# Expansion stages: the reciprocal-deviation split moves from one whole-length pass to per-chunk pieces inside the vector engine's loop, with the ScalarE Exp cut in two

A Trainium2 kernel in raw Bass, reviewed for correctness before it was run.

## The reference

~~~python
import numpy as np
import jax
import jax.numpy as jnp
def _softmax(x, axis=-1):
    return jax.nn.softmax(x, axis=axis)
def _gelu(x):
    return jax.nn.gelu(x, approximate=True)
def _silu(x):
    return jax.nn.silu(x)
def _sigmoid(x):
    return jax.nn.sigmoid(x)
def _layernorm(x, axis=-1, eps=1e-05):
    m = jnp.mean(x, axis=axis, keepdims=True)
    v = jnp.var(x, axis=axis, keepdims=True)
    return (x - m) / jnp.sqrt(v + eps)
def _scatter_add(tgt, idx, src, axis=0):
    return tgt.at[idx].add(src)
def _segment_sum(src, seg, n):
    return jax.ops.segment_sum(src, seg, n)
kernel_name = 'mk_vit_tower_d1_tok_img768_r4_95c473'
def setup_inputs(seed: int=0):
    np.random.seed(seed)
    _w = jnp.asarray
    def _rec_inputs():
        import jax
        import jax.numpy as jnp
        _rk = jax.random.key(seed)
        x = -0.00016672 + 0.999947 * jax.random.normal(jax.random.fold_in(_rk, 1), (64, 3, 96, 96), jnp.float32)
        return x
    x = _rec_inputs()
    def _L0_tok_setup():
        import jax, jax.numpy as jnp
        import numpy as np
        PATCH = 16
        def _patchify(x):
            B, C, H, W = x.shape
            Hp, Wp = (H // PATCH, W // PATCH)
            x = x.reshape(B, C, Hp, PATCH, Wp, PATCH)
            x = x.transpose(0, 2, 4, 1, 3, 5)
            return x.reshape(B, Hp * Wp, C * PATCH * PATCH)
        key = jax.random.key(seed)
        k1, k2, k3 = jax.random.split(key, 3)
        B, C, H, W = (64, 3, 96, 96)
        feat = 192
        in_dim = C * PATCH * PATCH
        x = jax.random.normal(k1, (B, C, H, W), dtype=jnp.float32)
        bound = 1.0 / np.sqrt(in_dim)
        W_proj = jax.random.uniform(k2, (feat, in_dim), minval=-bound, maxval=bound, dtype=jnp.float32)
        b_proj = jax.random.uniform(k3, (feat,), minval=-bound, maxval=bound, dtype=jnp.float32)
        return {'x': x, 'W_proj': W_proj, 'b_proj': b_proj}
    _L0_tok_all = _L0_tok_setup()
    _L0_tok_in = {k: v for k, v in _L0_tok_all.items() if k in ('W_proj', 'b_proj')}
    del _L0_tok_all
    def _L0_attn_setup():
        import jax, jax.numpy as jnp
        import numpy as np
        import math
        B, N, DIM = (8, 1024, 192)
        H, D = (12, 64)
        STAGES = 3
        LN_EPS = 1e-05
        def _ln(x, g, b):
            mu = jnp.mean(x, axis=-1, keepdims=True)
            var = jnp.mean(jnp.square(x - mu), axis=-1, keepdims=True)
            return (x - mu) * jax.lax.rsqrt(var + LN_EPS) * g + b
        def _mlp(x, W, b, g, be):
            return jax.nn.gelu(_ln(x @ W + b, g, be), approximate=False)
        key = jax.random.key(seed)
        ks = jax.random.split(key, 16)
        s = lambda i, shape, sc: jax.random.normal(ks[i], shape, jnp.float32) * sc
        return {'x': s(0, (B, N, DIM), 1.0), 'Wq': s(1, (DIM, H * D), DIM ** (-0.5)), 'Wk': s(2, (DIM, H * D), DIM ** (-0.5)), 'Wv': s(3, (DIM, H * D), DIM ** (-0.5)), 'pool_W': s(4, (STAGES, D, D), D ** (-0.5)), 'pool_b': jnp.zeros((STAGES, D), jnp.float32), 'pool_g': jnp.ones((STAGES, D), jnp.float32), 'pool_be': jnp.zeros((STAGES, D), jnp.float32), 'exp_W': s(5, (STAGES, D, D), D ** (-0.5)), 'exp_b': jnp.zeros((STAGES, D), jnp.float32), 'exp_g': jnp.ones((STAGES, D), jnp.float32), 'exp_be': jnp.zeros((STAGES, D), jnp.float32), 'Wo': s(6, (H * D, DIM), (H * D) ** (-0.5)), 'bo': jnp.zeros((DIM,), jnp.float32)}
    _L0_attn_all = _L0_attn_setup()
    _L0_attn_in = {k: v for k, v in _L0_attn_all.items() if k in ('Wq', 'Wk', 'Wv', 'pool_W', 'pool_b', 'pool_g', 'pool_be', 'exp_W', 'exp_b', 'exp_g', 'exp_be', 'Wo', 'bo')}
    del _L0_attn_all
    def _L0_ffn_setup():
        import jax, jax.numpy as jnp
        import numpy as np
        D = 192
        I = 768
        E = 8
        K = 2
        LIMIT = 10.0
        VOCAB = 8192
        def _expert(xf, W1, W2, W3):
            gate = jnp.minimum(xf @ W1, LIMIT)
            up = jnp.clip(xf @ W3, -LIMIT, LIMIT)
            return jax.nn.silu(gate) * up @ W2
        key = jax.random.key(seed)
        ks = jax.random.split(key, 10)
        s = 0.02
        return {'x': jax.random.normal(ks[0], (1, 512, D), dtype=jnp.float32), 'input_ids': jax.random.randint(ks[1], (1, 512), 0, VOCAB, dtype=jnp.int64), 'gate_w': jax.random.normal(ks[2], (D, E), dtype=jnp.float32) * s, 'gate_bias': jnp.zeros((E,), dtype=jnp.float32), 'w1': jax.random.normal(ks[3], (E, D, I), dtype=jnp.float32) * s, 'w2': jax.random.normal(ks[4], (E, I, D), dtype=jnp.float32) * s, 'w3': jax.random.normal(ks[5], (E, D, I), dtype=jnp.float32) * s, 'w1s': jax.random.normal(ks[6], (D, I), dtype=jnp.float32) * s, 'w2s': jax.random.normal(ks[7], (I, D), dtype=jnp.float32) * s, 'w3s': jax.random.normal(ks[8], (D, I), dtype=jnp.float32) * s}
    _L0_ffn_all = _L0_ffn_setup()
    _L0_ffn_in = {k: v for k, v in _L0_ffn_all.items() if k in ('input_ids', 'gate_w', 'gate_bias', 'w1', 'w2', 'w3', 'w1s', 'w2s', 'w3s')}
    del _L0_ffn_all
    return {'x': x, 'L0_tok_W_proj': _L0_tok_in['W_proj'], 'L0_tok_b_proj': _L0_tok_in['b_proj'], 'L0_attn_Wq': _L0_attn_in['Wq'], 'L0_attn_Wk': _L0_attn_in['Wk'], 'L0_attn_Wv': _L0_attn_in['Wv'], 'L0_attn_pool_W': _L0_attn_in['pool_W'], 'L0_attn_pool_b': _L0_attn_in['pool_b'], 'L0_attn_pool_g': _L0_attn_in['pool_g'], 'L0_attn_pool_be': _L0_attn_in['pool_be'], 'L0_attn_exp_W': _L0_attn_in['exp_W'], 'L0_attn_exp_b': _L0_attn_in['exp_b'], 'L0_attn_exp_g': _L0_attn_in['exp_g'], 'L0_attn_exp_be': _L0_attn_in['exp_be'], 'L0_attn_Wo': _L0_attn_in['Wo'], 'L0_attn_bo': _L0_attn_in['bo'], 'L0_ffn_input_ids': _L0_ffn_in['input_ids'], 'L0_ffn_gate_w': _L0_ffn_in['gate_w'], 'L0_ffn_gate_bias': _L0_ffn_in['gate_bias'], 'L0_ffn_w1': _L0_ffn_in['w1'], 'L0_ffn_w2': _L0_ffn_in['w2'], 'L0_ffn_w3': _L0_ffn_in['w3'], 'L0_ffn_w1s': _L0_ffn_in['w1s'], 'L0_ffn_w2s': _L0_ffn_in['w2s'], 'L0_ffn_w3s': _L0_ffn_in['w3s']}
def reference(x, L0_tok_W_proj, L0_tok_b_proj, L0_attn_Wq, L0_attn_Wk, L0_attn_Wv, L0_attn_pool_W, L0_attn_pool_b, L0_attn_pool_g, L0_attn_pool_be, L0_attn_exp_W, L0_attn_exp_b, L0_attn_exp_g, L0_attn_exp_be, L0_attn_Wo, L0_attn_bo, L0_ffn_input_ids, L0_ffn_gate_w, L0_ffn_gate_bias, L0_ffn_w1, L0_ffn_w2, L0_ffn_w3, L0_ffn_w1s, L0_ffn_w2s, L0_ffn_w3s):
    import jax
    import jax.numpy as jnp
    def _L0_tok_ref(x, W_proj, b_proj):
        import jax, jax.numpy as jnp
        import numpy as np
        PATCH = 16
        def _patchify(x):
            B, C, H, W = x.shape
            Hp, Wp = (H // PATCH, W // PATCH)
            x = x.reshape(B, C, Hp, PATCH, Wp, PATCH)
            x = x.transpose(0, 2, 4, 1, 3, 5)
            return x.reshape(B, Hp * Wp, C * PATCH * PATCH)
        patches = _patchify(x)
        return jnp.einsum('bnk,fk->bnf', patches, W_proj) + b_proj
    def _L0_attn_ref(x, Wq, Wk, Wv, pool_W, pool_b, pool_g, pool_be, exp_W, exp_b, exp_g, exp_be, Wo, bo):
        import jax, jax.numpy as jnp
        import numpy as np
        import math
        B, N, DIM = (8, 1024, 192)
        H, D = (12, 64)
        STAGES = 3
        LN_EPS = 1e-05
        def _ln(x, g, b):
            mu = jnp.mean(x, axis=-1, keepdims=True)
            var = jnp.mean(jnp.square(x - mu), axis=-1, keepdims=True)
            return (x - mu) * jax.lax.rsqrt(var + LN_EPS) * g + b
        def _mlp(x, W, b, g, be):
            return jax.nn.gelu(_ln(x @ W + b, g, be), approximate=False)
        b, n, _ = x.shape
        def heads(y):
            return y.reshape(b, n, H, D).transpose(0, 2, 1, 3)
        q = heads(x @ Wq)
        k = heads(x @ Wk)
        v = heads(x @ Wv)
        fmap = lambda t: jax.nn.elu(t) + 1.0
        q = fmap(q)
        k = fmap(k)
        kc, vc = (k, v)
        for i in range(STAGES):
            s = kc.shape[2]
            if s > 1:
                pad = -s % 2
                if pad:
                    kc = jnp.pad(kc, ((0, 0), (0, 0), (0, pad), (0, 0)))
                    vc = jnp.pad(vc, ((0, 0), (0, 0), (0, pad), (0, 0)))
                kc = kc.reshape(b, H, -1, 2, D).mean(axis=3)
                kc = _mlp(kc, pool_W[i], pool_b[i], pool_g[i], pool_be[i])
                vc = vc.reshape(b, H, -1, 2, D).mean(axis=3)
        kc = kc / math.sqrt(kc.shape[2])
        kv = jnp.einsum('bhnd,bhne->bhde', kc, vc)
        out = jnp.einsum('bhnd,bhde->bhne', q, kv)
        k_sum = kc.sum(axis=2, keepdims=True)
        q_k_sum = jnp.sum(q * k_sum, axis=-1, keepdims=True)
        out = out / (q_k_sum + 1e-06)
        for i in reversed(range(STAGES)):
            out = _mlp(out, exp_W[i], exp_b[i], exp_g[i], exp_be[i])
        out = out.transpose(0, 2, 1, 3).reshape(b, n, H * D)
        return out @ Wo + bo
    def _L0_ffn_ref(x, input_ids, gate_w, gate_bias, w1, w2, w3, w1s, w2s, w3s):
        import jax, jax.numpy as jnp
        import numpy as np
        D = 192
        I = 768
        E = 8
        K = 2
        LIMIT = 10.0
        VOCAB = 8192
        def _expert(xf, W1, W2, W3):
            gate = jnp.minimum(xf @ W1, LIMIT)
            up = jnp.clip(xf @ W3, -LIMIT, LIMIT)
            return jax.nn.silu(gate) * up @ W2
        B, T, _ = x.shape
        flat = x.reshape(-1, D)
        N = flat.shape[0]
        scores = jnp.sqrt(jax.nn.softplus(flat @ gate_w))
        routed_scores = scores + gate_bias
        _, indices = jax.lax.top_k(routed_scores, K)
        weights = jnp.take_along_axis(scores, indices, axis=1)
        weights = weights / jnp.clip(weights.sum(axis=-1, keepdims=True), 1e-06)
        combine = jnp.zeros((N, E), dtype=weights.dtype)
        combine = combine.at[jnp.arange(N)[:, None], indices].add(weights)
        y = _expert(flat, w1s, w2s, w3s)
        gate_h = jnp.minimum(jnp.einsum('td,edi->eti', flat, w1), LIMIT)
        up_h = jnp.clip(jnp.einsum('td,edi->eti', flat, w3), -LIMIT, LIMIT)
        h = jax.nn.silu(gate_h) * up_h
        out_e = jnp.einsum('eti,eid->etd', h, w2)
        routed = jnp.einsum('etd,te->td', out_e, combine)
        return (y + routed).reshape(B, T, D)
    h = _L0_tok_ref(x, L0_tok_W_proj, L0_tok_b_proj)
    h = h + _L0_attn_ref(_layernorm(h, axis=-1), L0_attn_Wq, L0_attn_Wk, L0_attn_Wv, L0_attn_pool_W, L0_attn_pool_b, L0_attn_pool_g, L0_attn_pool_be, L0_attn_exp_W, L0_attn_exp_b, L0_attn_exp_g, L0_attn_exp_be, L0_attn_Wo, L0_attn_bo)
    h = h + _L0_ffn_ref(_layernorm(h, axis=-1), L0_ffn_input_ids, L0_ffn_gate_w, L0_ffn_gate_bias, L0_ffn_w1, L0_ffn_w2, L0_ffn_w3, L0_ffn_w1s, L0_ffn_w2s, L0_ffn_w3s)
    return h
_drawn_inputs = setup_inputs
def setup_inputs(seed=0):
    import zlib
    import numpy as np
    out = dict(_drawn_inputs(seed))
    spreads = {'L0_attn_pool_b': (0.0, 0.8),
     'L0_attn_pool_g': (1.0, 0.6),
     'L0_attn_pool_be': (0.0, 0.8),
     'L0_attn_exp_b': (0.0, 0.1),
     'L0_attn_exp_g': (1.0, 0.2),
     'L0_attn_exp_be': (0.0, 0.1),
     'L0_attn_bo': (0.0, 0.1),
     'L0_ffn_gate_bias': (0.0, 0.498)}
    factors = {'L0_ffn_gate_w': 4.918,
     'L0_ffn_w1': 3.313,
     'L0_ffn_w2': 3.303,
     'L0_ffn_w3': 3.307,
     'L0_ffn_w1s': 2.873,
     'L0_ffn_w2s': 2.884,
     'L0_ffn_w3s': 2.877}
    for name, (base, spread) in spreads.items():
        noise = np.random.default_rng([zlib.crc32(name.encode()), seed]).standard_normal(out[name].shape)
        drawn = base * np.exp(spread * noise) if base else spread * noise
        out[name] = jnp.asarray(drawn.astype(out[name].dtype))
    for name, factor in factors.items():
        out[name] = (out[name] * factor).astype(out[name].dtype)
    return out
~~~

## The kernel before

This version passed the check below.

Parts that the change does not touch are left out, as marked.

~~~python
from contextlib import ExitStack
import concourse.bass as bass
from concourse import mybir
F32 = mybir.dt.float32
BF16 = mybir.dt.bfloat16
F16 = mybir.dt.float16
I32 = mybir.dt.int32
U32 = mybir.dt.uint32
ALU = mybir.AluOpType
ACT = mybir.ActivationFunctionType
AX = mybir.AxisListType
ds = bass.ds
IMAGES, TOKENS_PER_IMAGE = 64, 36
TOKENS = IMAGES * TOKENS_PER_IMAGE
PATCH_DIM, DIM, HEADS, HEAD_DIM = 768, 192, 12, 64
HALF = DIM // 2
STAGES = 3
PAIRS = HEADS // 2
TILE = 128
TILES = TOKENS // TILE
CHUNK = 384
CHUNKS = TOKENS // CHUNK
GROUP_IMAGES = 4
GROUP = GROUP_IMAGES * TOKENS_PER_IMAGE
GROUPS = IMAGES // GROUP_IMAGES
POOLED = 5
GROUP_ROWS = GROUP_IMAGES * POOLED
K1, K2, K3 = TOKENS // 2, TOKENS // 4, IMAGES * POOLED
LN_EPS = 1e-5
DEN_EPS = 1e-6
QUADS = HEADS // 4
EXPERTS, HIDDEN = 8, 768
LIMIT = 10.0
LN_EXP_TABLES = "natural_log_exp_and_others"
SILU_LIMIT = 9.999546021312976
UNITS = 3
UNIT = HIDDEN // UNITS
W13 = 2 * 2 * HIDDEN
W2 = (HIDDEN // 128) * DIM
SCALE = 16.0
STAGE = 512
STAGE2 = 384
C13, C2 = W13 // STAGE, W2 // STAGE2
CHUNKS_W = C13 + C2
SHARED = EXPERTS - 1
ROUTED_TILES = 44
ROW = 2 * DIM + 2
N144 = TILES * EXPERTS
def build(nc, dram, out):
    ctx = ExitStack()
    with ctx:
        def sb(name, shape, dt=F32):
            return ctx.enter_context(nc.sbuf_tensor(name, shape, dt))
        def sem(name):
            return ctx.enter_context(nc.semaphore(name))
        resid = sb("resid", [128, TILES, DIM])
        arena = sb("arena", [128, EXPERTS * (W13 + W2)])
        ARENA_B = 8256 + TILES
# ... lines 59 to 62 left out
        PREP, SMALL_LOADS, N_CONST = 7, 5, 51
# ... lines 64 to 124 left out
        PAD = 8
# ... lines 126 to 176 left out
        bank = [ctx.enter_context(nc.psum_tensor(f"bank{i}", [128, 512], F32)) for i in range(8)]
# ... lines 178 to 194 left out
        PADS = -(-ROUTED_TILES // PAD)
        EARLY = 5
        FIRST = 6
# ... lines 198 to 206 left out
        class Pass:
            def __init__(self, name, product=True, consumed=True):
                if product:
# ... lines 210 to 212 left out
                    self.sums = sem(f"{name}_sums")
                    self.var_out = sem(f"{name}_var_out")
                self.rb_ps = sem(f"{name}_rb_ps")
                self.z_out = sem(f"{name}_z_out")
# ... lines 217 to 220 left out
        q_f = sem("q_proj_ps"), sem("q_exp"), sem("q_min"), sem("q_map")
        ks = [Pass("k0"), Pass("k1"), Pass("k2", consumed=False)]
        es = [Pass("e0", product=False, consumed=False), Pass("e1", consumed=False), Pass("e2")]
        rchain = sem("rchain")
        r_ready = sem("r_ready")
        r_log = sem("r_log")
        r_exp = sem("r_exp")
        k_main = sem("k_main")
        v_ps = sem("v_ps")
# ... lines 230 to 242 left out
        def s_pe(pe, P, n, c, p):
            pe.wait_ge(P.y_sq, c * PAIRS + p + 4)
            if p == 0:
                pe.wait_ge(P.var_out, c + 1)
            pe.matmul(bank[6][0:96, 0:n], ind[:, 96 * p:96 * p + 96], sqb[:, p % 3, 0:n],
                      start=(p == 0), stop=(p == PAIRS - 1)).then_inc(P.sums, 1)
        def f_act(act, P, s, n, c, p):
            act.wait_ge(P.y_ps, c * PAIRS + p + 1)
            act.wait_ge(P.sums, c * PAIRS + p + 1)
            act.activation(sqb[:, p % 3, 0:n], bank[3 + p % 3][:, 0:n], ACT.Square,
                           bias=bias_of(s)).then_inc(P.y_sq, 1)
        def f_dve(dve, P, s, dst, n, c, p):
            dve.wait_ge(P.y_sq, c * PAIRS + p + 4)
            dve.tensor_scalar(dst, bank[3 + p % 3][:, 0:n], bias_of(s), None,
                              ALU.add).then_inc(P.y_out, 1)
        def var_dve(dve, P, n, c):
            dve.wait_ge(P.sums, c * PAIRS + PAIRS + 3)
            dve.tensor_copy(var[:, ds(c * n, n)], bank[6][0:96, 0:n]).then_inc(P.var_out, 1)
        def r_act(act, P, chunks, length, n):
            act.preload_act_table_set(LN_EXP_TABLES)
            act.wait_ge(P.var_out, chunks + 1)
            act.activation(var[:, 0:length], var[:, 0:length], ACT.Ln, bias=eps[0:96, :]).then_inc(r_log, 1)
            act.wait_ge(r_log, n + 1)
            act.activation(rstd[:, 0:length], var[:, 0:length], ACT.Exp, scale=-0.5).then_inc(r_exp, 1)
        def split_dve(dve, src, dst, length, chain, n):
            dve.tensor_copy(dst[:, 0:length], src[:, 0:length]).then_inc(chain, 1)
            dve.wait_ge(chain, n + 1)
            dve.tensor_tensor(src[:, 0:length], src[:, 0:length], dst[:, 0:length],
                              ALU.subtract).then_inc(chain, 1)
            dve.wait_ge(chain, n + 2)
            dve.tensor_copy(dst[32:64, 0:length], src[32:64, 0:length]).then_inc(chain, 1)
            dve.tensor_copy(dst[64:96, 0:length], src[64:96, 0:length]).then_inc(chain, 1)
            dve.wait_ge(chain, n + 4)
            return dve.tensor_tensor(dst[64:96, 0:length], src[64:96, 0:length], dst[64:96, 0:length],
                                     ALU.subtract)
        def r_dve(dve, length, n):
            dve.wait_ge(r_exp, n + 1)
            split_dve(dve, rstd, rsplit, length, rchain, 4 * n).then_inc(r_ready, 1)
        def b_pe(pe, P, n, c, p):
            pe.wait_ge(P.z_out, c * PAIRS + p + 1)
            pe.matmul(bank[p % 3][:, 0:n], sel[:, p, :], rsplit[:, ds(c * n, n)],
                      start=True, stop=True).then_inc(P.rb_ps, 1)
        def z_dve(dve, P, src, n, c, p):
            dve.wait_ge(P.rb_ps, c * PAIRS + p + 1)
            dve.wait_ge(P.g_out, c * PAIRS + p + 1)
            dve.tensor_tensor(zb[:, p % 3, 0:n], src, bank[p % 3][:, 0:n], ALU.mult).then_inc(P.z_out, 1)
        def g_act(act, P, s, n, c, p, consumed=True):
            act.wait_ge(P.z_out, c * PAIRS + p + 4)
            if consumed:
                act.wait_ge(P.next_out, c * PAIRS + p + 1)
            act.activation(gb[:, p % 3, 0:n], zb[:, p % 3, 0:n], ACT.Gelu, bias=shift_of(s),
                           scale=gain_of(s)).then_inc(P.g_out, 1)
        def chunks_with_ends(eng, body):
            body(0, False, True)
            with eng.Fori(1, CHUNKS - 1) as c:
                body(c, True, True)
            body(CHUNKS - 1, True, False)
        KSTAGE = [(kp1, CHUNK, K1 // CHUNK), (kp2, K2 // 2, 2), (kc3, K3, 1)]
        def loop(eng, n, body):
            if n == 1:
                body(0)
            else:
                with eng.Fori(0, n) as c:
                    body(c)
# ... lines 307 to 319 left out
        core_sum = sem("core_sum")
        core_var = sem("core_var")
        mv_out = sem("mv_out")
        wo_read = sem("wo_read")
# ... lines 324 to 363 left out
        KB = PATCH_DIM // 128
        @block.sync
        def _(sp):
# ... lines 367 to 387 left out
            def store_chunk(e, q):
# ... lines 389 to 393 left out
                for part, at in ((values, first), (rests, first + rest)):
                    sp.dma_start(dram["parts"][ds(e, 1), 0:rows, at:at + n].rearrange("a p n -> p (a n)"),
                                 part[0:rows, b, 0:n]).then_inc(split_in[b], 16)
            def weights_to_dram(k0, count, e0):
                for q in range(2):
                    if k0:
                        sp.wait_ge(split_in[q % 3], 32 * (k0 // 3))
                    load_chunk(e0, q)
                def expert(e, more):
                    k = e * CHUNKS_W
                    for q in range(CHUNKS_W):
# ... lines 405 to 417 left out
            weights_to_dram(0, FIRST, 0)
            sp.wait_ge(q_f[3], CHUNKS * PAIRS + 3)
            sp.dma_start(wo, dram["wo"]).then_inc(wo_in, 16)
            def load_expert(place, e, what, done):
# ... lines 422 to 427 left out
            weights_to_dram(FIRST * CHUNKS_W, EXPERTS + 1 - FIRST, FIRST)
            sp.wait_ge(core_y_out, 2 * GROUPS + 2)
            for b in range(3):
                sp.wait_ge(split_in[b], 32 * (EXPERTS + 1) * CHUNKS_W // 3)
# ... lines 432 to 460 left out
        def _(pool):
# ... lines 462 to 514 left out
            assert n_const[0] == N_CONST, n_const[0]
            def split_experts(e0, count):
                def expert(e):
                    for q in range(CHUNKS_W):
# ... lines 519 to 524 left out
                        scale = scale16[0:rows, 0:1].to_broadcast([rows, n])
                        pool.tensor_tensor(values[0:rows, b, 0:n], src, scale, ALU.mult).then_inc(split, 1)
                        pool.wait_ge(split, k * 3 + 1)
                        pool.tensor_tensor(src, src, scale, ALU.mult).then_inc(split, 1)
                        pool.wait_ge(split, k * 3 + 2)
                        pool.tensor_tensor(rests[0:rows, b, 0:n], src, values[0:rows, b, 0:n],
                                           ALU.subtract).then_inc(split, 1)
                if e0 == 0:
                    expert(0)
# ... lines 534 to 536 left out
            pool.wait_ge(v_out, PAIRS)
            pool.wait_ge(ks[0].y_ps, 1)
            for blocks in (kblk, vblk, vw):
                pool.memset(blocks, 0.0).then_inc(blocks_zero, 1)
            pool.wait_ge(blocks_zero, 3)
            pool.wait_ge(ks[2].g_out, PAIRS + 3)
            with pool.Fori(0, GROUPS // 2) as it:
                for b in range(2):
                    g = it * 2 + b
                    pool.wait_ge(core_vw, g + 1)
                    for src, dst in ((kc3, kblk), (vcT, vblk)):
                        for odd in range(2):
                            for a in range(2):
                                rows = slice(64 * a, 64 * a + 64)
                                first = 64 * odd + 32 * a
                                pool.tensor_copy(
                                    dst[rows, b, odd::2, first:first + GROUP_ROWS],
                                    src[rows, odd::2, ds(g * GROUP_ROWS, GROUP_ROWS)]).then_inc(core_kv, 1)
            pool.wait_ge(core_kv, 8 * GROUPS)
            split_experts(FIRST, EXPERTS + 1 - FIRST)
            pool.wait_ge(wo_read, TILES + 3)
            pool.memset(pad_rows, 0.0).then_inc(pad_set, 1)
            pool.wait_ge(pad_set, 1)
            pool.iota(pad_rows.bitcast(I32).rearrange("p (a r) -> p a r", a=PAD)[:, :, DIM], [[0, PAD]],
                      base=2 * TOKENS, channel_multiplier=1).then_inc(pad_set, 1)
            pool.wait_ge(pad_set, 2)
            for m in range(0, ROUTED_TILES, PAD):
# ... lines 564 to 567 left out
            for k in range(2):
                pool.iota(row_dest, [[TILE, TILES]], base=k * TOKENS, channel_multiplier=1).then_inc(pad_set, 1)
                pool.wait_ge(pad_set, 3 + k)
                pool.wait_ge(slots_ready, 1)
# ... lines 572 to 587 left out
        def _(pe):
# ... lines 589 to 641 left out
            for i in range(STAGES):
                buf, n, chunks = KSTAGE[i]
                if i == 0:
                    pe.wait_ge(k_f[4], CHUNKS * PAIRS + 3)
                    pe.wait_ge(v_out, PAIRS)
                else:
                    pe.wait_ge(ks[i - 1].next_out, 3 + KSTAGE[i - 1][2] * PAIRS)
                def f_body(c):
                    for p in range(PAIRS):
# ... lines 651 to 654 left out
                loop(pe, chunks, f_body)
                pe.wait_ge(r_ready, i + 1)
                def g_body(c):
                    for p in range(PAIRS):
                        b_pe(pe, ks[i], n, c, p)
                loop(pe, chunks, g_body)
            pe.wait_ge(ks[2].z_out, 3 + PAIRS)
            with pe.Fori(0, CHUNKS) as c:
                for p in range(PAIRS):
                    project(wq, q_f[0], q_f[3], c, p)
            pe.wait_ge(q_f[3], 3 + CHUNKS * PAIRS)
            def core_a(it, b):
                g = it * 2 + b
# ... lines 668 to 706 left out
            def core_st(it, b):
                g = it * 2 + b
                pe.wait_ge(core_sq, g * 2 + 4)
                pe.wait_ge(core_var, g + 1)
                for p in range(PAIRS):
                    mm = pe.matmul(bank[6][0:96, 0:GROUP], ind[:, 96 * p:96 * p + 96], sq[:, p, :],
# ... lines 713 to 718 left out
                core_yy(it, b)
                if not last:
                    core_d(it + b, 1 - b)
                    core_v(it + b, 1 - b)
                core_st(it, b)
            core_a(0, 0)
            core_d(0, 0)
            core_v(0, 0)
            with pe.Fori(0, GROUPS // 2 - 1) as it:
                core_step(it, 0)
                core_step(it, 1)
            core_step(GROUPS // 2 - 1, 0)
            core_step(GROUPS // 2 - 1, 1, last=True)
            for i in range(STAGES - 1):
                G, Fn = es[i], es[i + 1]
                pe.wait_ge(r_ready, STAGES + i + 1)
                def gf_body(c, before, more):
                    for p in range(PAIRS):
                        if p + 2 < PAIRS:
                            b_pe(pe, G, CHUNK, c, p + 2)
                        elif more:
                            b_pe(pe, G, CHUNK, c + 1, p + 2 - PAIRS)
                        f_pe(pe, Fn, gb[:, p % 3, :], wbd[:, 2 * STAGES - 2 - i, :], CHUNK, c, p,
                             lambda: pe.wait_ge(G.g_out, c * PAIRS + p + 4))
                        if p:
                            s_pe(pe, Fn, CHUNK, c, p - 1)
                        elif before:
                            s_pe(pe, Fn, CHUNK, c - 1, PAIRS - 1)
                b_pe(pe, G, CHUNK, 0, 0)
                b_pe(pe, G, CHUNK, 0, 1)
                chunks_with_ends(pe, gf_body)
                s_pe(pe, Fn, CHUNK, CHUNKS - 1, PAIRS - 1)
            pe.wait_ge(r_ready, 2 * STAGES)
            G = es[2]
            pe.wait_ge(wo_in, 16)
            pe.wait_ge(G.y_out, 3 + CHUNKS * PAIRS)
            def go_body(c, more):
                for p in range(PAIRS):
                    if p + 2 < PAIRS:
                        b_pe(pe, G, CHUNK, c, p + 2)
                    elif more:
                        b_pe(pe, G, CHUNK, c + 1, p + 2 - PAIRS)
                    pe.wait_ge(G.g_out, c * PAIRS + p + 4)
                    for j in range(3):
                        if p == 0:
                            pe.wait_ge(wo_read, c * 3 + j + 1)
                        mm = pe.matmul(bank[3 + j][:, 0:DIM], gb[:, p % 3, j * TILE:(j + 1) * TILE], wo[:, p, :],
                                       start=(p == 0), stop=(p == PAIRS - 1))
                    mm.then_inc(G.next_out, 1)
            b_pe(pe, G, CHUNK, 0, 0)
            b_pe(pe, G, CHUNK, 0, 1)
            with pe.Fori(0, CHUNKS - 1) as c:
                go_body(c, True)
            go_body(CHUNKS - 1, False)
            pe.wait_ge(G.z_out, 3 + CHUNKS * PAIRS)
            pe.wait_ge(wo_read, 3 + TILES)
            with pe.Fori(0, TILES // 2) as it:
# ... lines 776 to 880 left out
        def _(act):
# ... lines 882 to 891 left out
            act.sem_inc(core_sq, 2)
            for P in ks + es[1:]:
                act.sem_inc(P.y_sq, 3)
            for P in ks + es:
                act.sem_inc(P.g_out, 3)
            act.sem_inc(x2T_out, 2)
            act.sem_inc(hidT_out, 3)
            act.sem_inc(silu_out, 3)
            act.preload_act_table_set(LN_EXP_TABLES)
            def norm1(t, b):
                act.wait_ge(ln1_stat, t + 1)
                act.activation(lnv[:, b:b + 1], mv1[:, b, 1:2], ACT.Ln, bias=eps[:, :]).then_inc(ln1_act, 1)
                act.wait_ge(ln1_act, t * 2 + 1)
                act.activation(rs1[:, b:b + 1], lnv[:, b:b + 1], ACT.Exp, scale=-0.5).then_inc(ln1_act, 1)
            with act.Fori(0, TILES // 2) as it:
                for b in range(2):
# ... lines 908 to 913 left out
            for p in range(PAIRS):
                act.wait_ge(v_ps, p + 1)
                act.activation(vcT[:, p, :], bank[4 + p % 2][:, 0:K3], ACT.Copy, scale=1.0 / 8).then_inc(v_out, 1)
            def exp_unit(S, used, c, p):
                act.wait_ge(S[0], c * PAIRS + p + 1)
                act.wait_ge(used, c * PAIRS + p + 1)
                act.activation(gb[:, p % 3, :], bank[p % 3][:, 0:CHUNK], ACT.Exp).then_inc(S[1], 1)
            with act.Fori(0, CHUNKS) as c:
                for p in range(PAIRS):
                    exp_unit(k_f, k_f[4], c, p)
            for i in range(STAGES):
                buf, n, chunks = KSTAGE[i]
                act.wait_ge(prep, PREP)
                act.preload_act_table(ACT.Gelu)
                def f_body(c):
                    for p in range(PAIRS):
                        f_act(act, ks[i], i, n, c, p)
                loop(act, chunks, f_body)
                r_act(act, ks[i], chunks, n * chunks, i)
                act.preload_act_table(ACT.Gelu)
                def g_body(c):
                    for p in range(PAIRS):
                        if i < 2:
                            g_act(act, ks[i], i, n, c, p)
                        else:
                            act.wait_ge(ks[i].z_out, c * PAIRS + p + 4)
                            act.activation(kc3[:, p, :], zb[:, p % 3, 0:n], ACT.Gelu, bias=shift_of(i),
                                           scale=gain_of(i)).then_inc(ks[i].g_out, 1)
                loop(act, chunks, g_body)
            act.preload_act_table(ACT.Exp)
            with act.Fori(0, CHUNKS) as c:
                for p in range(PAIRS):
                    exp_unit(q_f, q_f[3], c, p)
            act.wait_ge(blocks_zero, 3)
            def vw_copy(it, b):
# ... lines 949 to 951 left out
                for odd in range(2):
                    rows = slice(64 * odd, 64 * odd + 64)
                    act.activation(vw[rows, b, odd::2, :],
                                   bank[0][rows, 0:QUADS * 128].rearrange("p (q e) -> p q e", q=QUADS),
                                   ACT.Copy).then_inc(core_vw_out, 1)
            def square(it, b):
                g = it * 2 + b
                act.wait_ge(core_y, g + 3)
                act.wait_ge(core_sum, g + 1)
                for q in range(2):
                    act.activation(sq[:, 3 * q:3 * q + 3, :],
                                         bank[4 + q][:, 0:3 * GROUP].rearrange("p (a t) -> p a t", a=3),
                                         ACT.Square, bias=bias_of(2 * STAGES - 1)).then_inc(core_sq, 1)
            vw_copy(0, 0)
            with act.Fori(0, GROUPS // 2 - 1) as it:
                square(it, 0)
                vw_copy(it, 1)
                square(it, 1)
                vw_copy(it + 1, 0)
            square(GROUPS // 2 - 1, 0)
            vw_copy(GROUPS // 2 - 1, 1)
            square(GROUPS // 2 - 1, 1)
            act.preload_act_table_set(LN_EXP_TABLES)
            act.wait_ge(core_var, GROUPS + 1)
            act.activation(var[:, :], var[:, :], ACT.Ln, bias=eps[0:96, :]).then_inc(r_log, 1)
            act.wait_ge(r_log, STAGES + 1)
            act.activation(rstd[:, :], var[:, :], ACT.Exp, scale=-0.5).then_inc(r_exp, 1)
            for i in range(STAGES):
                G = es[i]
                s = 2 * STAGES - 1 - i
                act.preload_act_table(ACT.Gelu)
                def gf_body(c, before, more):
                    for p in range(PAIRS):
                        g_act(act, G, s, CHUNK, c, p, consumed=(i == STAGES - 1))
                        if i < STAGES - 1:
                            if p:
                                f_act(act, es[i + 1], s - 1, CHUNK, c, p - 1)
                            elif before:
                                f_act(act, es[i + 1], s - 1, CHUNK, c - 1, PAIRS - 1)
                if i < STAGES - 1:
                    chunks_with_ends(act, gf_body)
                    f_act(act, es[i + 1], s - 1, CHUNK, CHUNKS - 1, PAIRS - 1)
                    r_act(act, es[i + 1], CHUNKS, TOKENS, STAGES + 1 + i)
                else:
                    with act.Fori(0, CHUNKS) as c:
                        gf_body(c, False, False)
            act.preload_act_table_set(LN_EXP_TABLES)
            act.wait_ge(mv_out, TILES)
            act.activation(ln2[:, :], mv2[:, :, 1], ACT.Ln, bias=eps[:, :]).then_inc(ln2_log, 1)
            act.wait_ge(ln2_log, 1)
            act.activation(rs2[:, :], ln2[:, :], ACT.Exp, scale=-0.5).then_inc(ln2_r, 1)
            with act.Fori(0, TILES // 2) as it:
                for b in range(2):
                    t = it * 2 + b
                    act.wait_ge(x2T_ps, t + 1)
                    act.wait_ge(logit_ps, t + 1)
                    act.activation(xT[:, b, :, :],
                                   bank[b][0:HALF, 0:2 * TILE].rearrange("p (h t) -> p h t", h=2),
                                   ACT.Copy).then_inc(x2T_out, 1)
            act.wait_ge(rt_abs, 1)
            act.activation(rt[:, 2, :], rt[:, 1, :], ACT.Exp, scale=-1.0).then_inc(rt_exp, 1)
            act.wait_ge(rt_exp, 1)
            act.activation(rt[:, 3, :], rt[:, 2, :], ACT.Ln, bias=1.0).then_inc(rt_ln, 1)
            act.wait_ge(rt_sp, 1)
            act.activation(rt[:, 2, :], rt[:, 1, :], ACT.Sqrt).then_inc(rt_sqrt, 1)
            def turned(n, b):
                act.wait_ge(row_used, n + 1)
                act.wait_ge(gu_ps, n * UNITS - 3) if not isinstance(n, int) or n >= 2 else None
                act.activation(xT16[:, b, :, :],
                               bank16[7][0:HALF, 0:4 * TILE].rearrange("p (k t) -> p k t", k=4),
                               ACT.Copy).then_inc(xT_out, 1)
            def silu(n, u):
                act.wait_ge(gu_ps, n * UNITS + u + 1)
                act.wait_ge(hid_out, n * UNITS + u - 2) if not isinstance(n, int) or n >= 1 else None
                act.activation(sgate[:, u, :], bank[u][:, 0:UNIT], ACT.Silu, scale=1.0 / SCALE).then_inc(silu_out, 1)
            def hid_copy(n, u):
                act.wait_ge(hidT_ps, n * UNITS + u + 1)
                act.wait_ge(y_ps, n * UNITS + u - 2) if not isinstance(n, int) or n >= 1 else None
                act.activation(hidT[:, u, :, :], bank16[3 + u][:, 0:512].rearrange("p (k t) -> p k t", k=4),
                               ACT.Copy).then_inc(hidT_out, 1)
            def tile(n, b, first=False, more=True):
                for u in range(UNITS):
                    silu(n, u)
                    if u == 0 and more:
                        turned(n + 1, 1 - b)
                    if u == 2:
# ... lines 1038 to 1051 left out
            for c in range(CHUNKS):
                act.wait_ge(comb, 3 * c + 3)
                act.dma_start(out[c * CHUNK:(c + 1) * CHUNK, :].rearrange("(t p) d -> p t d", p=TILE),
                              resid[:, c * 3:c * 3 + 3, :]).then_inc(stored, 16)
            act.wait_ge(stored, 16 * CHUNKS)
        @block.vector
        def _(dve):
            def routing():
                count = [0]
                def step(ins, signal=None):
                    if signal is None:
                        count[0] += 1
                        ins.then_inc(rt_step, 1)
                        dve.wait_ge(rt_step, count[0])
                    else:
                        ins.then_inc(signal, 1)
# ... lines 1068 to 1178 left out
            with dve.Fori(0, TILES // 2) as it:
                for b in range(2):
# ... lines 1181 to 1191 left out
                    dve.tensor_scalar(xrow[:, b, :], hrow[:, b, :], mv1[:, b, 0:1], rs1[:, b:b + 1],
                                      ALU.subtract, ALU.mult).then_inc(x1_ready, 1)
            dve.wait_ge(x1T_ready, TILES + 2)
            xv = x1T[0:HALF].rearrange("p h (i t) -> p (h i) t", t=TOKENS_PER_IMAGE)
# ... lines 1196 to 1200 left out
            dve.wait_ge(prep, 2)
            dve.tensor_scalar(wmean[:, :], wsum[:, :], 1.0 / HEAD_DIM, None, ALU.mult).then_inc(prep, 1)
            dve.wait_ge(prep, 3)
            for a in range(2):
                rows, cols = slice(64 * a, 64 * a + 64), slice(64 * a, 64 * a + 64)
                dve.tensor_tensor(wbd[rows, :, cols], wbd[rows, :, cols],
                                  wmean[rows, :].unsqueeze(2).to_broadcast([64, 2 * STAGES, 64]),
                                  ALU.subtract).then_inc(prep, 1)
            dve.wait_ge(prep, 5)
            dve.tensor_scalar(wbd[:, 0:STAGES, :], wbd[:, 0:STAGES, :], 0.5, None, ALU.mult).then_inc(prep, 1)
            dve.wait_ge(bmean_ready, 1)
            dve.tensor_tensor(bcen[:, :], vecs[:, 0:2 * STAGES], bank[7][:, 0:2 * STAGES],
                              ALU.subtract).then_inc(prep, 1)
            dve.wait_ge(prep, PREP)
            def feature_map(S, dst, c, p):
# ... lines 1216 to 1226 left out
            for i in range(STAGES):
                buf, n, chunks = KSTAGE[i]
                P = ks[i]
# ... lines 1230 to 1235 left out
                def g_body(c):
# ... lines 1237 to 1252 left out
                    if i < 2:
                        pool_pair(PAIRS - 1)
                loop(dve, chunks, g_body)
            with dve.Fori(0, CHUNKS) as c:
                for p in range(PAIRS):
                    feature_map(q_f, q_y[:, p, ds(c * CHUNK, CHUNK)], c, p)
            def masked(it, b):
                g = it * 2 + b
                dve.wait_ge(core_s, g + 1)
                dve.tensor_tensor(sm[:, b, :, :], bank[1][:, 0:QUADS * GROUP].rearrange("p (q t) -> p q t", q=QUADS),
                                  mask[:, :].unsqueeze(1).to_broadcast([128, QUADS, GROUP]), ALU.mult).then_inc(core_sm, 1)
            def inverse(it, b):
                g = it * 2 + b
                dve.wait_ge(core_den, g + 1)
                dve.wait_ge(core_rb, g) if not isinstance(g, int) or g > 0 else None
                dve.tensor_scalar(den[:, :], bank[2][0:96, 0:GROUP], DEN_EPS, None, ALU.add).then_inc(core_chain, 1)
                dve.wait_ge(core_chain, g * 6 + 2)
# ... lines 1270 to 1272 left out
            def normalised(it, b):
                g = it * 2 + b
                dve.wait_ge(core_rb, g + 1)
                dve.tensor_tensor(sn[:, b, :, :], sm[:, b, :, :],
                                  bank[3][:, 0:QUADS * GROUP].rearrange("p (q t) -> p q t", q=QUADS),
                                  ALU.mult).then_inc(core_sn, 1)
            def y_copy(it, b):
                g = it * 2 + b
# ... lines 1281 to 1285 left out
                dve.wait_ge(core_sum, g + 2)
                dve.tensor_copy(var[:, ds(g * GROUP, GROUP)], bank[6][0:96, 0:GROUP]).then_inc(core_var, 1)
            def core_step(it, b, last=False):
                normalised(it, b)
                if not last:
                    masked(it + b, 1 - b)
                    inverse(it + b, 1 - b)
                y_copy(it, b)
            masked(0, 0)
            inverse(0, 0)
            with dve.Fori(0, GROUPS // 2 - 1) as it:
                core_step(it, 0)
                core_step(it, 1)
            core_step(GROUPS // 2 - 1, 0)
            core_step(GROUPS // 2 - 1, 1, last=True)
            r_dve(dve, TOKENS, STAGES)
            rows = [hrow[:, 0, :], hrow[:, 1, :], xrow[:, 0, :]]
            for i in range(STAGES):
                G = es[i]
                s = 2 * STAGES - 1 - i
                def z(c, p):
                    z_dve(dve, G, q_y[:, p, ds(c * CHUNK, CHUNK)], CHUNK, c, p)
                def to_sbuf(c, p):
                    f_dve(dve, es[i + 1], s - 1, q_y[:, p, ds(c * CHUNK, CHUNK)], CHUNK, c, p)
                def residual(c):
                    dve.wait_ge(G.next_out, c * PAIRS + PAIRS + 3)
                    for j in range(3):
                        dve.tensor_tensor(rows[j], bank[3 + j][:, 0:DIM],
                                          resid[:, ds(c * 3 + j, 1), :].rearrange("p a d -> p (a d)"),
                                          ALU.add).then_inc(ln2_chain, 1)
                    dve.wait_ge(ln2_chain, c * 9 + 3)
# ... lines 1317 to 1320 left out
                        dve.tensor_tensor(resid[:, ds(c * 3 + j, 1), :], bank[3 + j][:, 0:DIM].unsqueeze(1),
                                          resid[:, ds(c * 3 + j, 1), :], ALU.add).then_inc(wo_read, 1)
                def aggregate(c):
                    for j in range(3):
                        dve.bn_aggr(mv1[:, j, :], stats[:, j, :]).then_inc(ln2_chain, 1)
                    dve.wait_ge(ln2_chain, c * 9 + 9)
                    for j in range(3):
                        dve.tensor_scalar(mv2[:, ds(c * 3 + j, 1), :], mv1[:, j, :].unsqueeze(1), 1.0, None,
                                          ALU.mult).then_inc(mv_out, 1)
                def gf_body(c, before, more):
                    for p in range(PAIRS):
                        if p + 1 < PAIRS:
                            z(c, p + 1)
                        elif more:
                            z(c + 1, 0)
                        if i < STAGES - 1:
                            if p == 0 and before:
                                to_sbuf(c - 1, PAIRS - 1)
                            if p == 1 and before:
                                var_dve(dve, es[i + 1], CHUNK, c - 1)
                            if p:
                                to_sbuf(c, p - 1)
                        elif before and p == 0:
                            residual(c - 1)
                        elif before and p == 1:
                            aggregate(c - 1)
                z(0, 0)
                chunks_with_ends(dve, gf_body)
                if i < STAGES - 1:
                    to_sbuf(CHUNKS - 1, PAIRS - 1)
                    var_dve(dve, es[i + 1], CHUNK, CHUNKS - 1)
                    r_dve(dve, TOKENS, STAGES + 1 + i)
                else:
                    residual(CHUNKS - 1)
                    aggregate(CHUNKS - 1)
            dve.wait_ge(ln2_r, 1)
            dve.wait_ge(wo_read, TILES + 3)
            def x2(it, b):
                t = it * 2 + b
                for dst in (xrow[:, b, :].unsqueeze(1), x2part(t, 0)):
                    dve.tensor_scalar(dst, resid[:, ds(t, 1), :], mv2[:, ds(t, 1), 0], rs2[:, ds(t, 1)],
                                      ALU.subtract, ALU.mult).then_inc(x2_out, 1)
                dve.wait_ge(x2_out, t * 3 + 2)
                dve.tensor_tensor(x2part(t, 1), xrow[:, b, :].unsqueeze(1), x2part(t, 0),
                                  ALU.subtract).then_inc(x2_out, 1)
            def logits(it, b):
                t = it * 2 + b
# ... lines 1368 to 1380 left out
            def hidden(n, u):
# ... lines 1382 to 1384 left out
                dve.wait_ge(up_out, n * UNITS + u + 4)
                dve.wait_ge(hidT_ps, n * UNITS + u - 2) if not isinstance(n, int) or n >= 1 else None
                for dst in (hsplit[:, u, 0, :], hid[:, u, :]):
                    dve.scalar_tensor_tensor(out=dst, in0=sgate[:, u, :], scalar=SILU_LIMIT, in1=sup[:, u, :],
                                             op0=ALU.min, op1=ALU.mult).then_inc(hid_parts, 1)
                dve.wait_ge(hid_parts, (n * UNITS + u) * 2 + 2)
                dve.tensor_tensor(hsplit[:, u, 1, :], hid[:, u, :], hsplit[:, u, 0, :],
                                  ALU.subtract).then_inc(hid_out, 1)
            def finish(n, b, shared, m=None):
                dve.wait_ge(y_ps, (n + 1) * UNITS)
                if shared:
                    dve.scalar_tensor_tensor(out=resid[:, ds(n, 1), :], in0=bank[6][:, 0:DIM].unsqueeze(1),
                                             scalar=1.0 / (SCALE * SCALE), in1=resid[:, ds(n, 1), :], op0=ALU.mult,
                                             op1=ALU.add).then_inc(y_read, 1)
                else:
                    dve.wait_ge(y_stored[b], m * 16) if not isinstance(m, int) or m > 0 else None
                    dve.tensor_copy(orow[:, b, :], bank[6][:, 0:DIM]).then_inc(y_read, 1)
            def tile(n, finish_before=None):
# ... lines 1403 to 1421 left out
            for t in range(TILES):
                dve.wait_ge(returned[t // 3], 32)
                for k, done in ((0, comb_step), (1, comb)):
                    dve.scalar_tensor_tensor(out=resid[:, t, :], in0=gath[:, k, t, :], scalar=small[:, 2 + k, t:t + 1],
                                             in1=resid[:, t, :], op0=ALU.mult, op1=ALU.add).then_inc(done, 1)
                    if k == 0:
                        dve.wait_ge(comb_step, t + 1)
def kernel(**inputs):
# ... lines 1430 to 1433 left out
    P = 16
# ... lines 1435 to 1460 left out
    dram = {k: nc.dram_tensor(f"in_{k}", v.shape, F32, kind="ExternalInput").ap() for k, v in arrays.items()}
    dram["slots"] = nc.dram_tensor("slots", (ROUTED_TILES * TILE, ROW), F16).ap()
    dram["parts"] = nc.dram_tensor("parts", (EXPERTS + 1, 128, 2 * (W13 + W2)), F16).ap()
    dram["expert_out"] = nc.dram_tensor("expert_out", (2 * TOKENS + TILE, DIM), F32).ap()
    out = nc.dram_tensor("out", (TOKENS, DIM), F32, kind="ExternalOutput").ap()
# ... lines 1466 to 1469 left out
~~~

## The change

Before each expansion stage, VectorE used to split all 2304 columns of `rstd` into three low-precision parts while TensorE and ScalarE waited. The change splits only the first 384-column chunk up front and does chunk c+1 in the middle of chunk c's work, through the new `r_chunk`. ScalarE issues the Exp as a short head and a long rest, so the first chunk can start early. TensorE waits for each chunk's split just before its first broadcast matmul, and the core's Ln/Exp code is folded into `r_act`.

~~~diff
--- before.py
+++ after.py
@@ -257,14 +257,17 @@
                               ALU.add).then_inc(P.y_out, 1)
         def var_dve(dve, P, n, c):
             dve.wait_ge(P.sums, c * PAIRS + PAIRS + 3)
             dve.tensor_copy(var[:, ds(c * n, n)], bank[6][0:96, 0:n]).then_inc(P.var_out, 1)
-        def r_act(act, P, chunks, length, n):
+        def r_act(act, var_out, count, length, n, heads=()):
             act.preload_act_table_set(LN_EXP_TABLES)
-            act.wait_ge(P.var_out, chunks + 1)
+            act.wait_ge(var_out, count)
             act.activation(var[:, 0:length], var[:, 0:length], ACT.Ln, bias=eps[0:96, :]).then_inc(r_log, 1)
             act.wait_ge(r_log, n + 1)
-            act.activation(rstd[:, 0:length], var[:, 0:length], ACT.Exp, scale=-0.5).then_inc(r_exp, 1)
+            start = 0
+            for end in (*heads, length):
+                act.activation(rstd[:, start:end], var[:, start:end], ACT.Exp, scale=-0.5).then_inc(r_exp, 1)
+                start = end
         def split_dve(dve, src, dst, length, chain, n):
             dve.tensor_copy(dst[:, 0:length], src[:, 0:length]).then_inc(chain, 1)
             dve.wait_ge(chain, n + 1)
             dve.tensor_tensor(src[:, 0:length], src[:, 0:length], dst[:, 0:length],
@@ -277,8 +280,21 @@
                                      ALU.subtract)
         def r_dve(dve, length, n):
             dve.wait_ge(r_exp, n + 1)
             split_dve(dve, rstd, rsplit, length, rchain, 4 * n).then_inc(r_ready, 1)
+        def r_chunk(dve, i, c):
+            n = 4 * (STAGES + i * CHUNKS + c)
+            cols = ds(c * CHUNK, CHUNK)
+            dve.wait_ge(r_exp, STAGES + 2 * i + (1 if isinstance(c, int) and c == 0 else 2))
+            dve.tensor_scalar(rsplit[:, cols], rstd[:, cols], 1.0, None, ALU.mult).then_inc(rchain, 1)
+            dve.wait_ge(rchain, n + 1)
+            dve.tensor_tensor(rstd[:, cols], rstd[:, cols], rsplit[:, cols], ALU.subtract).then_inc(rchain, 1)
+            dve.wait_ge(rchain, n + 2)
+            for rows in (slice(32, 64), slice(64, 96)):
+                dve.tensor_scalar(rsplit[rows, cols], rstd[rows, cols], 1.0, None, ALU.mult).then_inc(rchain, 1)
+            dve.wait_ge(rchain, n + 4)
+            dve.tensor_tensor(rsplit[64:96, cols], rstd[64:96, cols], rsplit[64:96, cols],
+                              ALU.subtract).then_inc(r_ready, 1)
         def b_pe(pe, P, n, c, p):
             pe.wait_ge(P.z_out, c * PAIRS + p + 1)
             pe.matmul(bank[p % 3][:, 0:n], sel[:, p, :], rsplit[:, ds(c * n, n)],
                       start=True, stop=True).then_inc(P.rb_ps, 1)
@@ -730,14 +746,16 @@
             core_step(GROUPS // 2 - 1, 0)
             core_step(GROUPS // 2 - 1, 1, last=True)
             for i in range(STAGES - 1):
                 G, Fn = es[i], es[i + 1]
-                pe.wait_ge(r_ready, STAGES + i + 1)
+                pe.wait_ge(r_ready, STAGES + i * CHUNKS + 1)
                 def gf_body(c, before, more):
                     for p in range(PAIRS):
                         if p + 2 < PAIRS:
                             b_pe(pe, G, CHUNK, c, p + 2)
                         elif more:
+                            if p + 2 == PAIRS:
+                                pe.wait_ge(r_ready, STAGES + i * CHUNKS + c + 2)
                             b_pe(pe, G, CHUNK, c + 1, p + 2 - PAIRS)
                         f_pe(pe, Fn, gb[:, p % 3, :], wbd[:, 2 * STAGES - 2 - i, :], CHUNK, c, p,
                              lambda: pe.wait_ge(G.g_out, c * PAIRS + p + 4))
                         if p:
@@ -747,17 +765,19 @@
                 b_pe(pe, G, CHUNK, 0, 0)
                 b_pe(pe, G, CHUNK, 0, 1)
                 chunks_with_ends(pe, gf_body)
                 s_pe(pe, Fn, CHUNK, CHUNKS - 1, PAIRS - 1)
-            pe.wait_ge(r_ready, 2 * STAGES)
+            pe.wait_ge(r_ready, STAGES + (STAGES - 1) * CHUNKS + 1)
             G = es[2]
             pe.wait_ge(wo_in, 16)
             pe.wait_ge(G.y_out, 3 + CHUNKS * PAIRS)
             def go_body(c, more):
                 for p in range(PAIRS):
                     if p + 2 < PAIRS:
                         b_pe(pe, G, CHUNK, c, p + 2)
                     elif more:
+                        if p + 2 == PAIRS:
+                            pe.wait_ge(r_ready, STAGES + (STAGES - 1) * CHUNKS + c + 2)
                         b_pe(pe, G, CHUNK, c + 1, p + 2 - PAIRS)
                     pe.wait_ge(G.g_out, c * PAIRS + p + 4)
                     for j in range(3):
                         if p == 0:
@@ -928,9 +948,9 @@
                 def f_body(c):
                     for p in range(PAIRS):
                         f_act(act, ks[i], i, n, c, p)
                 loop(act, chunks, f_body)
-                r_act(act, ks[i], chunks, n * chunks, i)
+                r_act(act, ks[i].var_out, chunks + 1, n * chunks, i)
                 act.preload_act_table(ACT.Gelu)
                 def g_body(c):
                     for p in range(PAIRS):
                         if i < 2:
@@ -970,13 +990,9 @@
                 vw_copy(it + 1, 0)
             square(GROUPS // 2 - 1, 0)
             vw_copy(GROUPS // 2 - 1, 1)
             square(GROUPS // 2 - 1, 1)
-            act.preload_act_table_set(LN_EXP_TABLES)
-            act.wait_ge(core_var, GROUPS + 1)
-            act.activation(var[:, :], var[:, :], ACT.Ln, bias=eps[0:96, :]).then_inc(r_log, 1)
-            act.wait_ge(r_log, STAGES + 1)
-            act.activation(rstd[:, :], var[:, :], ACT.Exp, scale=-0.5).then_inc(r_exp, 1)
+            r_act(act, core_var, GROUPS + 1, TOKENS, STAGES, heads=(CHUNK,))
             for i in range(STAGES):
                 G = es[i]
                 s = 2 * STAGES - 1 - i
                 act.preload_act_table(ACT.Gelu)
@@ -990,9 +1006,9 @@
                                 f_act(act, es[i + 1], s - 1, CHUNK, c - 1, PAIRS - 1)
                 if i < STAGES - 1:
                     chunks_with_ends(act, gf_body)
                     f_act(act, es[i + 1], s - 1, CHUNK, CHUNKS - 1, PAIRS - 1)
-                    r_act(act, es[i + 1], CHUNKS, TOKENS, STAGES + 1 + i)
+                    r_act(act, es[i + 1].var_out, CHUNKS + 1, TOKENS, STAGES + 1 + i, heads=(CHUNK,))
                 else:
                     with act.Fori(0, CHUNKS) as c:
                         gf_body(c, False, False)
             act.preload_act_table_set(LN_EXP_TABLES)
@@ -1297,9 +1313,8 @@
                 core_step(it, 0)
                 core_step(it, 1)
             core_step(GROUPS // 2 - 1, 0)
             core_step(GROUPS // 2 - 1, 1, last=True)
-            r_dve(dve, TOKENS, STAGES)
             rows = [hrow[:, 0, :], hrow[:, 1, :], xrow[:, 0, :]]
             for i in range(STAGES):
                 G = es[i]
                 s = 2 * STAGES - 1 - i
@@ -1332,8 +1347,10 @@
                         if p + 1 < PAIRS:
                             z(c, p + 1)
                         elif more:
                             z(c + 1, 0)
+                        if p == 2 and more:
+                            r_chunk(dve, i, c + 1)
                         if i < STAGES - 1:
                             if p == 0 and before:
                                 to_sbuf(c - 1, PAIRS - 1)
                             if p == 1 and before:
@@ -1343,14 +1360,14 @@
                         elif before and p == 0:
                             residual(c - 1)
                         elif before and p == 1:
                             aggregate(c - 1)
+                r_chunk(dve, i, 0)
                 z(0, 0)
                 chunks_with_ends(dve, gf_body)
                 if i < STAGES - 1:
                     to_sbuf(CHUNKS - 1, PAIRS - 1)
                     var_dve(dve, es[i + 1], CHUNK, CHUNKS - 1)
-                    r_dve(dve, TOKENS, STAGES + 1 + i)
                 else:
                     residual(CHUNKS - 1)
                     aggregate(CHUNKS - 1)
             dve.wait_ge(ln2_r, 1)
~~~

## The check

The check is the build for the chip, then a run in the instruction-level simulator with its race detector on. The run must end, and the outputs must be finite and agree with the reference within bounds. The ways it can end:

A. it passes
B. a data race: two accesses to the same memory (SBUF, PSUM or DRAM) that nothing orders, a PSUM bank conflict among them
C. a semaphore race: a wait that different increments can meet, or an increment or clear that is not ordered with a wait and can change what the wait sees
D. deadlock or hang: instructions wait on each other for ever, whether the build finds the cycle, the simulator stops, or the run times out
E. NaN or inf turns up in an output or on the way
F. wrong values: finite, but they differ from the reference by more than the check allows
G. a read of memory that was never written or still holds another tile's data, or an access out of bounds
H. the build refuses the kernel: no space, an operand or instruction that the hardware rules do not allow, or a check of the builder such as low-precision accumulation
I. the chip stops the program with an error

## The review, before the run

**Counts, `r_exp`.** The three pooling calls have `heads=()` and leave it at 3. Each expansion call adds two: 4,5, then 6,7, then 8,9. `r_chunk` waits for `STAGES + 2 * i + 1` on chunk 0 and `+ 2` otherwise, so 4/5, 6/7, 8/9. This matches. Both Exps are on one in-order engine. Meeting single counts of back-to-back increments is already done with `wo_read`.

**`r_log`.** n is 0 to 5 with one increment each, and the wait is n+1. Safe.

**`rchain`.** Pooling leaves 12. `r_chunk` adds four per chunk from base `4 * (STAGES + i * CHUNKS + c)`: 12, 16, up to 80. Issue order is chunk 0 before `z(0, 0)`, then c+1 at `p == 2 and more` for c = 0 to 4. That is six per stage, in order.

**`r_ready`.** The value after chunk c of stage i is 3+6i+c+1. TensorE waits for 3+6i+1 at entry and for 3+6i+c+2 at p=4, just before `b_pe(c + 1, 0)`. Stage 2 enters at 16 and its last wait is 21, the final value. The old `2 * STAGES` wait is gone. No shown waiter keeps the old numbering.

**Deadlock.** TensorE's p=4 wait needs VectorE to pass `z(c, 3)`, `to_sbuf(c, 0)` and `var_dve(c - 1)`, or `residual`/`aggregate` in stage 2.
- These need `b_pe(c, 3)` (TensorE p=1), `f_pe(c, 0)` (p=0), `s_pe(c - 1, 5)` (p=0), or the previous chunk's output product.
- All are issued before p=4. `r_chunk` itself waits only on ScalarE's finished Exps and its own chain. There is no cycle.

**`rsplit`.** VectorE writes chunk c+1 while TensorE reads chunk c, and the columns are disjoint. Overwriting in the next stage follows `rb_ps` waits that cover every earlier read. Only the last operation signals `r_ready`, but it runs after `wait_ge(rchain, n + 4)`, so all rows are complete.

**`rstd`.** It now lives through the stage. ScalarE's rewrite waits for `var_out` at `CHUNKS + 1`. That follows the chain `r_ready` of chunk 5, `b_pe`, `sums`, `var_dve`. The Exp's rest writes columns from 384 on while VectorE changes columns 0 to 383, so these are disjoint.

**`var`.** `var_dve` for chunk 0 overwrites columns 0 to 383 at c=1, p=1. By then `r_chunk(i, 1)` at c=0, p=2 has waited for both Exps, so no Exp is still reading.

**Stage boundaries in PSUM.** At stage entry, banks 0 to 6 are reused on initial semaphore credits. The ordering comes from the `r_ready` entry wait. `r_chunk(i, 0)` still follows the last `to_sbuf` and `var_dve` in VectorE order and follows ScalarE's squares through `r_exp`. The guarantee is the same as before. Same-engine reads of `q_y` in the next stage are still preceded by the chain waits.

**Same-engine hazards in `r_chunk`.** Every read after write and every overwrite has a `rchain` wait before it: n+1, n+2, n+4. The two row copies touch separate rows.

**Numerics and operands.** Multiplying by 1.0 replaces `tensor_copy`, so rounding is unchanged. Each two-input operation starts both inputs in the same quadrant, so the Trainium skill's VectorE hang condition (page "VectorE: DVE Perf Modes") does not arise. Six chunks of 384 cover 2304 exactly, with no unwritten column.

**Least trust.** The longer life of `rstd` deserves the least trust. Its placement and the SP loads into the arena are not shown, and a load there relying on the old early death of `rstd` would now race. The shown end-of-stage waits (`wo_read` at `TILES + 3`) come after all `r_chunk` work. A smaller doubt is integer-first expressions such as `STAGES + i * CHUNKS + c` with a loop register.

A 87%, B 4%, C 1%, D 2%, E 1%, F 2%, G 1%, H 2%, I 0%.

Forecast: A

## The result

The version passed the check.

## Which parts matter

Each of these was run through the same check:

- the change without its part at lines 734 to 740 (from `pe.wait_ge(r_ready, STAGES + i + 1)`) of the kernel before: failed with a data race ("RaceCondition: Single-core race (core 0) / READ(arena) without proper synchronization with prior op WRITE(arena) which is DVE instruction #617, but this READ is only synchronized with DVE instructions through #616. / Prior Instruction I-7140 : DVE TensorScalarPtr wait:S[r_exp]>=5 out=[dt.bfloat16@arena_set+58752:[[67584, 96], [1, 384]]] in=[dt.float32@arena_set+27264:[[33792, 96], [1, 384]], 1] op0=AluOpType.mult reverse0=False op1=AluOpType.bypass reverse1=False apply_transpose=False is_tensor_scalar_addr=False is_scalar_tensor_tensor=False is_tensor_te")

## Why

The change replaces one barrier per stage by one hand-over per chunk. It holds because each chunk has its own count on both sides.

**TensorE's read of `rsplit`.** VectorE writes chunk c+1 in `r_chunk` while TensorE works on chunk c. The order comes from `pe.wait_ge(r_ready, STAGES + i * CHUNKS + c + 2)`, placed just before `b_pe(pe, G, CHUNK, c + 1, p + 2 - PAIRS)` at p=4. `r_ready` stands at 3 after the pooling stages and rises by one per chunk, so 3 + 6i + c + 2 is met only when chunk c+1 of stage i is split.

The run without the part at lines 734 to 740 decides that this part is needed. It failed with a race on `arena`. The write named is a multiply by 1.0, 384 columns wide, with bf16 output and `wait:S[r_exp]>=5`. In `r_chunk` that is stage 0 (3 + 0 + 2), a chunk after the first.

For stage 0 the old entry wait, `STAGES + i + 1`, and the new one are both 4. The missing wait inside the loop is therefore enough to explain the report.

`#616` and `#617` fit this too. Without the new wait, `b_pe(1, 0)` needs `z_out` at 7. With three starting credits, which the `3 + ...` waits on `z_out` imply, that is the fourth product, `z(0, 3)`. The next VectorE instruction is the first operation of `r_chunk(0, 1)`. The message as printed does not name the reader, so that match is a count, not a reading.

**The entry wait.** For stage 1 it is 3 + 6 + 1 = 10. The old value 5 was already passed in stage 0, so TensorE could have read the previous stage's split. The run put the old entry wait back and dropped the wait inside the loop together, and reported one race, so the entry wait's own effect is not run.

**No deadlock.** In code order TensorE waits at p=4, before `b_pe(c + 1, 0)`. VectorE calls `r_chunk` at `p == 2`, before `z(c + 1, 0)` at p=5. Everything ahead of `r_chunk` on VectorE needs TensorE work issued at p=1 or earlier. Had `r_chunk` been put after `z(c + 1, 0)`, that product would wait for `rb_ps` from a matmul that TensorE holds back until `r_ready`, and both would stop. Not run.

**The divided Exp.** Chunk 0 waits for 4, 6, 8 and later chunks for 5, 7, 9. The head covers columns 0 to 383, so chunk 0 may start while the rest is written. The head's count alone does not show that ScalarE has written the later columns.

**`var` and `rstd`.** `var_dve` for chunk 0 comes at c=1, p=1. The wait for both Exps came earlier, at c=0, p=2. For stages 1 and 2, ScalarE rewrites `rstd` only after `act.wait_ge(var_out, count)` with `CHUNKS + 1`. That follows the last chunk's `var_dve`, which comes after all of the stage's `r_chunk` calls on VectorE.

**Inside `r_chunk`.** The waits at n+1, n+2 and n+4 separate each operation from the one whose result it needs. `rchain` runs from 12 to 84 at four per chunk, matching `4 * (STAGES + i * CHUNKS + c)`.

The passing run covers all of this together. No separate run covers the stage-2 waits in `go_body`, the Exp division, or multiplying by 1.0 in place of `tensor_copy`.

## On a chip

A pass does not show that the shorter lead-in saves time on a chip, and nothing shown times it. It also does not settle accuracy there: the Trainium skill (page "ScalarE: Activation LUTs") gives a measured `exp` error of up to 165 ULP on trn2, and nothing shown says how the simulator computes Exp.

## The review in hindsight

The forecast of A was right. The deciding step was the `r_ready` count: "TensorE waits for 3+6i+1 at entry and for 3+6i+c+2 at p=4, just before `b_pe(c + 1, 0)`", matched against one increment per chunk. The run without the TensorE part for stages 0 and 1 raced, and the report fits that hand-over. Its `wait:S[r_exp]>=5` agrees with the review's "4/5" for stage 0.

The deadlock step was also needed, since an added wait can close a cycle. The review listed what VectorE needs before `r_chunk` and placed each item before p=4 on TensorE.

The review gave its least trust to the longer life of `rstd`. The passing run showed no race there. The write named in the run without that part fits `rsplit`, of which the review wrote "the columns are disjoint". That sentence covers chunk c against chunk c+1. The ordering of the same chunk's write and read rests on `r_ready`: the review gave the signal's place under the buffer and TensorE's wait under counts.

## What to carry to other kernels

When a whole-buffer preparation is divided into pieces made inside the consumer's loop, give the consumer a wait for each piece, placed before its first read. The run without that part raced although the entry wait for stage 0 had the same value as before. Follow the consumer's other waits to the exact producer instruction they reach: here they fit a stop one instruction short of the new piece.
